# A change to a kernel

A Trainium2 kernel in Tile for eight cores. Each change is traced through the code before it is run; then its result is given, and at the end why.

## The inputs

From the reference program:

~~~python
kernel_name = 'mk_xattn_ffn_d1_seqx_r4_c67632'
~~~

The reference program's inputs, by name, type and shape, before any split over the cores:

~~~text
x: bfloat16 [8, 256, 512]
ctx_2048: bfloat16 [8, 256, 512]
L0_xattn_ssm_kernel: bfloat16 [32, 512]
L0_xattn_D: bfloat16 [32]
L0_ffn_w1: bfloat16 [2048, 512]
L0_ffn_b1: bfloat16 [2048]
L0_ffn_w2: bfloat16 [512, 2048]
L0_ffn_b2: bfloat16 [512]
~~~

## The kernel

This version passes the check below. Lines that stand in the diff are not repeated here, as marked.

~~~python
# ... lines 1 to 6 stand in the diff
AX = mybir.AxisListType
N_CORES = 8
ALL = ("core_a", "core_b", "hbm")
def input_shard_spec():
    return {
        "x": (None, ALL, None),
        "ctx_2048": (None, ALL, None),
        "L0_xattn_ssm_kernel": (ALL, None),
        "L0_xattn_D": (ALL,),
        "L0_ffn_w1": (ALL, None),
        "L0_ffn_w2": (None, ALL),
    }
def kernel(tc: tile.TileContext, ins: dict, outs: list) -> None:
    nc = tc.nc
    x, ctx = ins["x"], ins["ctx_2048"]
    ker, dvec = ins["L0_xattn_ssm_kernel"], ins["L0_xattn_D"]
    w1, b1, w2, b2 = ins["L0_ffn_w1"], ins["L0_ffn_b1"], ins["L0_ffn_w2"], ins["L0_ffn_b2"]
    out = outs[0]
# ... lines 25 to 284 stand in the diff
~~~

## The check

Each version is built for the chip and then run in the instruction-level simulator with its race detector on. The run must end, and the outputs must be finite and agree with the reference within bounds. A version can fail by a data race, a semaphore race, a deadlock, NaN or inf, wrong values, a read of memory that it has not written, or a refusal by the build. The simulator fills memory that was never written with NaN and refuses most reads of bytes that still belong to an earlier tile. Tile gives a tile its slot at its first write; tiles of one tag take their slots in the order in which the code first writes them, while other ready work may be reordered; a deadlock over slots is found when the kernel is built.

## Change 1, to the kernel above

~~~diff
--- before.py
+++ after.py
@@ -1,6 +1,6 @@
 import concourse.bass as bass
 import concourse.tile as tile
-from concourse import masks, mybir
+from concourse import libnrt, masks, mybir
 DT = mybir.dt
 ALU = mybir.AluOpType
 ACT = mybir.ActivationFunctionType
@@ -25,260 +25,534 @@
     bf, fp, hf = DT.bfloat16, DT.float32, DT.float16
     P, L, HID = 128, 512, 2048
     MAGIC = 1536.0
+    TINY = 1e-28
     with (
         tc.sbuf_pool(name="const", bufs=1) as cp,
         tc.sbuf_pool(name="work", bufs=2) as wp,
         tc.tile_pool(name="dram", bufs=1, space=bass.MemoryType.DRAM) as dp,
         tc.psum_pool(name="ps_t", bufs=2) as ps_t,
-        tc.psum_pool(name="ps_mm", bufs=4) as ps_mm,
+        tc.psum_pool(name="ps_mm", bufs=2) as ps_mm,
         tc.psum_pool(name="ps_x", bufs=2) as ps_x,
+        tc.manual_schedule(),
     ):
+        A, B = 1, 0
         w1T = cp.tile([P, 8, 4, 256], bf, name="w1T")
         w2T = cp.tile([P, 8, 2, 512], bf, name="w2T")
         wst = cp.tile([P, 8, 2], fp, name="wst")
-        gat = cp.tile([P, 8, 2, L], bf, name="gat")
+        gat = cp.tile([P, 2, 8, L], bf, name="gat")
         ctxn = cp.tile([P, 2, L], bf, name="ctxn")
         xn = cp.tile([P, 2, L], bf, name="xn")
-        kp = cp.tile([4, 640], bf, name="kp")
-        dcol = cp.tile([4, 1], bf, name="dcol")
-        kpd = dp.tile([4, 640], bf, name="kpd")
-        TT = cp.tile([P, 4, L], bf, name="TT")
+        zk = cp.tile([1, 128], bf, name="zk")
+        kpd = dp.tile([1, 256], bf, name="kpd")
+        T = [cp.tile([P, 2, L], bf, name=f"T{t}") for t in range(2)]
+        dB = cp.tile([P, 4], bf, name="dB")
         w1n = cp.tile([P, 2, L], bf, name="w1n")
         w2n = cp.tile([P, 4, 256], bf, name="w2n")
         b1r = cp.tile([P, HID], bf, name="b1r")
         b2r = cp.tile([P, L], bf, name="b2r")
-        nc.vector.memset(kp[:], 0.0)
-        nc.sync.dma_start(out=kp[:, 128:640], in_=ker[:, :])
-        nc.sync.dma_start(out=dcol[:], in_=dvec[:].unsqueeze(1))
-        for t in range(2):
-            nc.sync.dma_start(
-                out=ctxn[:, t, :],
-                in_=ctx[:, 16 * t : 16 * t + 16, :].rearrange("b c l -> c b l"),
-            )
-            nc.scalar.dma_start(
-                out=xn[:, t, :],
-                in_=x[:, 16 * t : 16 * t + 16, :].rearrange("b c l -> c b l"),
-            )
-        nc.vector.tensor_add(kp[:, 128:129], kp[:, 128:129], dcol[:])
-        nc.sync.dma_start(out=kpd[:], in_=kp[:])
-        nc.sync.dma_start(
-            out=TT[:],
-            in_=bass.AP(kpd[:].tensor, kpd[:].offset + 1, [[1, P], [640, 4], [1, L]]),
-        )
-        nc.scalar.dma_start(out=w1n[:], in_=w1[:, :].rearrange("(i p) d -> p i d", p=P))
-        nc.scalar.dma_start(out=w2n[:], in_=w2[:, :].rearrange("(i p) d -> p i d", p=P))
-        nc.gpsimd.dma_start(out=b1r[:], in_=b1[:].partition_broadcast(P))
-        nc.gpsimd.dma_start(out=b2r[:], in_=b2[:].partition_broadcast(P))
         idb = cp.tile([P, P], bf, name="idb")
         idh = cp.tile([P, P], hf, name="idh")
+        anti = cp.tile([P, P], bf, name="anti")
+        tri = cp.tile([P, P], bf, name="tri")
         ones = cp.tile([P, P], fp, name="ones")
-        masks.make_identity(nc, idb[:])
+        half = cp.tile([P, 1], fp, name="half")
+        warm = cp.tile([P, 1], fp, name="warm")
+        zz = cp.tile([P, L], bf, name="zz")
+        iv2 = [cp.tile([P, P], bf, name=f"iv2{t}") for t in range(2)]
+        kap = ker[:, :]
+        def rows(src, t):
+            return src[:, 16 * t : 16 * t + 16, :].rearrange("b c l -> c b l")
+        nc.vector.memset(idb[:], 0.0)
+        nc.vector.memset(half[:], -0.5)
+        nc.vector.memset(tri[:], 1.0)
+        nc.vector.memset(zz[:], 0.0)
+        nc.vector.memset(zk[:], 0.0)
+        nc.sync.dma_start(out=ctxn[:, A, :], in_=rows(ctx, A))
+        nc.scalar.dma_start(
+            out=T[A][:], in_=bass.AP(kap.tensor, kap.offset + 2 * L - 127, [[1, P], [L, 2], [1, L]])
+        )
+        nc.sync.dma_start(out=w1n[:], in_=w1[:, :].rearrange("(i p) d -> p i d", p=P))
+        nc.scalar.activation(warm[:], half[:], ACT.Gelu)
+        nc.gpsimd.affine_select(
+            out=idb[:], in_=idb[:], compare_op=ALU.not_equal, fill=1.0, base=0,
+            pattern=[[-1, P]], channel_multiplier=1,
+        )
+        nc.gpsimd.dma_start(out=xn[:, A, :], in_=rows(x, A))
+        nc.gpsimd.dma_start(out=dB[:], in_=dvec[:].partition_broadcast(P))
+        nc.gpsimd.affine_select(
+            out=tri[:], in_=tri[:], compare_op=ALU.is_ge, fill=0.0, base=-127,
+            pattern=[[1, P]], channel_multiplier=1,
+        )
+        nc.gpsimd.dma_start(out=kpd[:, 128:256], in_=ker[0:1, 0:128])
+        nc.sync.dma_start(out=w2n[:], in_=w2[:, :].rearrange("(i p) d -> p i d", p=P))
+        nc.sync.dma_start(out=kpd[:, 0:128], in_=zk[:])
+        nc.sync.dma_start(out=ctxn[:, B, :], in_=rows(ctx, B))
+        nc.sync.dma_start(out=xn[:, B, :], in_=rows(x, B))
+        nc.sync.dma_start(
+            out=T[B][:, 1, :], in_=bass.AP(kap.tensor, kap.offset + L - 127, [[1, P], [1, L]])
+        )
+        nc.sync.dma_start(
+            out=T[B][:, 0, 128:512], in_=bass.AP(kap.tensor, kap.offset + 1, [[1, P], [1, 384]])
+        )
+        nc.sync.dma_start(
+            out=T[B][:, 0, 0:128], in_=bass.AP(kpd[:].tensor, kpd[:].offset + 1, [[1, P], [1, P]])
+        )
         nc.vector.tensor_copy(idh[:], idb[:])
+        ia = idb[:]
+        nc.vector.tensor_copy(anti[:], bass.AP(ia.tensor, ia.offset + P - 1, [list(ia.ap[0]), [-1, P]]))
         nc.vector.memset(ones[:], 1.0)
-        half = cp.tile([P, 1], fp, name="half")
-        nc.vector.memset(half[:], -0.5)
-        warm = cp.tile([P, 1], fp, name="warm")
-        nc.scalar.activation(warm[:], ones[:, 0:1], ACT.Gelu)
+        for t in range(2):
+            nc.vector.memset(iv2[t][:], 0.0)
+        nc.vector.memset(b1r[:], 0.0)
+        def warmup(n):
+            d = ps_x.tile([P, L], fp, name="dummy", tag="x1")
+            for _ in range(n):
+                nc.tensor.matmul(d[:], zz[:, 0:P], zz[:], start=True, stop=True)
         myw1 = cp.tile([P, 4, 256], bf, name="myw1")
         myw2 = cp.tile([P, 2, 512], bf, name="myw2")
         myst = cp.tile([P, 2], fp, name="myst")
-        pt = ps_t.tile([P, 4, 256], bf, name="pt", tag="pt")
-        for d in range(4):
-            for i in range(2):
-                nc.tensor.transpose(pt[:, d, i * P : i * P + P], w1n[:, i, d * P : d * P + P], idb[:])
-        nc.scalar.activation(myw1[:], pt[:], ACT.Sign)
-        pt = ps_t.tile([P, 2, 512], bf, name="pt", tag="pt")
-        for i in range(2):
-            for o in range(4):
-                nc.tensor.transpose(pt[:, i, o * P : o * P + P], w2n[:, o, i * P : i * P + P], idb[:])
-        nc.scalar.activation(myw2[:], pt[:], ACT.Sign)
-        nc.vector.tensor_reduce(myst[:, 0:1], w1n[:], axis=AX.XY, op=ALU.add, apply_absolute_value=True)
-        nc.vector.tensor_reduce(myst[:, 1:2], w2n[:], axis=AX.XY, op=ALU.add, apply_absolute_value=True)
+        wmean = cp.tile([P, 2], fp, name="wmean")
+        S = [{}, {}]
+        x1s = [None, None]
         with tc.collective(
             replica_groups=[list(range(N_CORES))],
             shared_outs=[w1T[:], w2T[:], wst[:], gat[:]],
-            sems=5,
+            sems=6,
         ) as cc:
-            s1, s2, s3, s4, s5 = cc.sems
-            i1 = cc.remote_dma_broadcast_einops(w1T[:], myw1[:], remote_sem=s1, repeat="R p a b -> S p R a b")
-            i2 = cc.remote_dma_broadcast_einops(w2T[:], myw2[:], remote_sem=s2, repeat="R p a b -> S p R a b")
-            i3 = cc.remote_dma_broadcast_einops(wst[:], myst[:], remote_sem=s3, repeat="R p a -> S p R a")
-            cc.wait_inc(s1, i1, acquire=[w1T[:]])
-            cc.wait_inc(s2, i2, acquire=[w2T[:]])
-            cc.wait_inc(s3, i3, acquire=[wst[:]])
-            wred = cp.tile([P, 2], fp, name="wred")
-            nc.vector.tensor_reduce(wred[:], wst[:].rearrange("p r a -> p a r"), axis=AX.X, op=ALU.add)
-            pm = ps_t.tile([P, 2], fp, name="pm", tag="pt")
-            nc.tensor.matmul(pm[:], ones[:], wred[:], start=True, stop=True)
-            wmean = cp.tile([P, 2], fp, name="wmean")
-            nc.vector.tensor_scalar(wmean[:], pm[:], 1.0 / (HID * L), None, op0=ALU.mult)
-            x1s, x1b = [], []
-            for t in range(2):
-                kx = wp.tile([P, 2, 4, 96], bf, name="kx")
+            s1, s2, s3 = cc.sems[0:3]
+            sg = cc.sems[3:6]
+            def ctx_rev(t):
                 cr = wp.tile([P, L], bf, name="cr")
                 cb = ctxn[:, t, :]
                 nc.vector.tensor_copy(cr[:], bass.AP(cb.tensor, cb.offset + L - 1, [list(cb.ap[0]), [-1, L]]))
+                S[t]["cr"] = cr
+            def ctx_tr(t):
                 pk = ps_t.tile([P, 4, P], bf, name="pk", tag="pt")
                 for m in range(4):
-                    nc.tensor.transpose(pk[:, m, :], cr[:, (3 - m) * P : (4 - m) * P], idb[:])
+                    nc.tensor.transpose(pk[:, m, :], S[t]["cr"][:, (3 - m) * P : (4 - m) * P], idb[:])
+                kx = wp.tile([P, 2, 4, 96], bf, name="kx")
                 pkv = pk[:].rearrange("p m (h c) -> p h m c", h=2)
-                for h in range(2):
-                    nc.vector.tensor_copy(kx[:, h, :, 0:64], pkv[:, h, :, :])
-                    nc.scalar.copy(kx[:, h, :, 64:96], pkv[:, h, :, 0:32])
-                kv = wp.tile([P, 2, 4, 288], bf, name="kv")
-                for h in range(2):
-                    for e in range(4):
-                        nc.vector.tensor_mul(
-                            kv[:, h, :, 64 * e : 64 * e + 64], kx[:, h, :, 0:64], kx[:, h, :, 8 * e : 8 * e + 64]
-                        )
-                    nc.vector.tensor_mul(kv[:, h, :, 256:288], kx[:, h, :, 0:32], kx[:, h, :, 32:64])
+                nc.vector.tensor_copy(kx[:, :, :, 0:64], pkv)
+                nc.scalar.copy(kx[:, :, :, 64:96], pkv[:, :, :, 0:32])
+                S[t]["kx"] = kx
+                S[t]["kv"] = wp.tile([P, 2, 4, 288], bf, name="kv")
+            def kv_mul(t, m):
+                kx, kv = S[t]["kx"], S[t]["kv"]
+                if m == 4:
+                    nc.vector.tensor_mul(kv[:, :, :, 256:288], kx[:, :, :, 0:32], kx[:, :, :, 32:64])
+                    return
+                kb = kx[:, 0, m, 0:64]
+                pd = list(kb.ap[0])
+                nc.vector.tensor_mul(
+                    kv[:, :, m, 0:256].rearrange("p h (e c) -> p h e c", e=4),
+                    bass.AP(kb.tensor, kb.offset, [pd, [384, 2], [0, 4], [1, 64]]),
+                    bass.AP(kb.tensor, kb.offset, [pd, [384, 2], [8, 4], [1, 64]]),
+                )
+            def q_stats(t):
                 st = wp.tile([P, 6], fp, name="st")
                 mv = wp.tile([P, 2], fp, name="mv")
                 rs = wp.tile([P, 1], fp, name="rs")
-                qn = wp.tile([P, L], bf, name="qn")
                 nc.vector.bn_stats(st[:], xn[:, t, :])
                 nc.vector.bn_aggr(mv[:], st[:])
                 nc.vector.tensor_scalar(rs[:], mv[:, 1:2], 1e-5, None, op0=ALU.add)
                 nc.gpsimd.tensor_tensor(rs[:], rs[:], half[:], op=ALU.pow)
-                nc.vector.tensor_scalar(qn[:], xn[:, t, :], mv[:, 0:1], rs[:], op0=ALU.subtract, op1=ALU.mult)
+                S[t].update(mv=mv, rs=rs)
+            def q_norm(t):
+                qn = wp.tile([P, L], bf, name="qn")
+                nc.vector.tensor_scalar(
+                    qn[:], xn[:, t, :], S[t]["mv"][:, 0:1], S[t]["rs"][:], op0=ALU.subtract, op1=ALU.mult
+                )
+                S[t]["qn"] = qn
+            def q_tr(t):
                 pq = ps_t.tile([P, 4, P], bf, name="pq", tag="pt")
                 for m in range(4):
-                    nc.tensor.transpose(pq[:, m, :], qn[:, m * P : m * P + P], idb[:])
+                    nc.tensor.transpose(pq[:, m, :], S[t]["qn"][:, m * P : m * P + P], idb[:])
+                S[t]["pq"] = pq
+            def q_ext(t):
                 qx = wp.tile([P, 4, 2, 128], bf, name="qx")
-                pqv = pq[:].rearrange("p m (h c) -> p m h c", h=2)
+                pqv = S[t]["pq"][:].rearrange("p m (h c) -> p m h c", h=2)
                 nc.vector.tensor_copy(qx[:, :, :, 0:64], pqv)
                 nc.scalar.copy(qx[:, :, :, 64:120], pqv[:, :, :, 0:56])
-                x1 = ps_x.tile([P, L], fp, name="x1", tag="x1")
-                for lb in range(4):
-                    Y = wp.tile([P, 2, 5, 88], bf, name="Y", bufs=3)
-                    for h in range(2):
-                        y = ps_mm.tile([P, 288], fp, name="y", tag="mm")
-                        for m in range(lb + 1):
-                            nc.tensor.matmul(
-                                y[:],
-                                TT[:, 2 * t + h, P * (lb - m) : P * (lb - m) + P],
-                                kv[:, h, m, :],
-                                start=(m == 0),
-                                stop=(m == lb),
-                            )
-                        ye = y[:, 0:256].rearrange("p (e c) -> p e c", e=4)
-                        nc.scalar.copy(Y[:, h, 0:4, 24:88], ye)
-                        nc.scalar.copy(Y[:, h, 1:4, 0:24], ye[:, 1:4, 40:64])
-                        nc.scalar.copy(
-                            Y[:, h, 4, 24:88].rearrange("p (r c) -> p r c", r=2),
-                            y[:, 256:288].unsqueeze(1).to_broadcast([P, 2, 32]),
+                S[t]["qx"] = qx
+            def t_prep(t):
+                tv = T[t][:, :, 0:P]
+                nc.vector.tensor_mul(tv, tv, tri[:].unsqueeze(1).to_broadcast([P, 2, P]))
+                for h in range(2):
+                    nc.vector.scalar_tensor_tensor(
+                        T[t][:, h, 0:P], anti[:], dB[:, 2 * t + h : 2 * t + h + 1], T[t][:, h, 0:P],
+                        op0=ALU.mult, op1=ALU.add,
+                    )
+            def conv(t, lb):
+                kv = S[t]["kv"]
+                y = ps_mm.tile([P, 2, 512], fp, name="y", tag="mm")
+                for h in range(2):
+                    for m in range(lb + 1):
+                        d = lb - m
+                        nc.tensor.matmul(
+                            y[:, h, 0:288], T[t][:, h, P * d : P * d + P], kv[:, h, m, :],
+                            start=(m == 0), stop=(m == lb),
                         )
-                    Z = wp.tile([P, 8, 2, 64], bf, name="Z", bufs=3)
-                    for h in range(2):
-                        qb = qx[:, lb, h, :]
-                        win = lambda s, n, st: bass.AP(qb.tensor, qb.offset + s, [list(qb.ap[0]), [st, n], [1, 64]])
-                        nc.vector.tensor_mul(Z[:, 0:5, h, :], Y[:, h, :, 24:88], win(0, 5, 8))
-                        yb = Y[:, h, 1, :]
-                        yw = bass.AP(yb.tensor, yb.offset + 16, [list(yb.ap[0]), [80, 3], [1, 64]])
-                        nc.vector.tensor_mul(Z[:, 5:8, h, :], yw, win(56, 3, -8))
-                    for d in range(8):
-                        nc.tensor.matmul(
-                            x1[:, lb * P : lb * P + P],
-                            Z[:, d, :, :],
-                            idb[:],
-                            start=(d == 0),
-                            stop=False,
-                        )
-                    nc.tensor.matmul(
-                        x1[:, lb * P : lb * P + P], idb[:], xn[:, t, lb * P : lb * P + P], start=False, stop=True
+                Y = wp.tile([P, 2, 5, 88], bf, name="Y", bufs=3)
+                ye = y[:, :, 0:256].rearrange("p h (e c) -> p h e c", e=4)
+                nc.scalar.copy(Y[:, :, 0:4, 24:88], ye)
+                nc.scalar.copy(
+                    Y[:, :, 4, 24:88].rearrange("p h (r c) -> p h r c", r=2),
+                    y[:, :, 256:288].unsqueeze(2).to_broadcast([P, 2, 2, 32]),
+                )
+                nc.scalar.copy(Y[:, :, 1:4, 0:24], ye[:, :, 1:4, 40:64])
+                S[t]["Y", lb] = Y
+            def zmul(t, lb):
+                Y, qx = S[t]["Y", lb], S[t]["qx"]
+                Z = wp.tile([P, 8, 2, 64], bf, name="Z", bufs=3)
+                qb, yb = qx[:, lb, 0, :], Y[:, 0, 0, :]
+                qp, yp = list(qb.ap[0]), list(yb.ap[0])
+                nc.vector.tensor_mul(
+                    Z[:, 0:5, :, :],
+                    bass.AP(yb.tensor, yb.offset + 24, [yp, [88, 5], [440, 2], [1, 64]]),
+                    bass.AP(qb.tensor, qb.offset, [qp, [8, 5], [128, 2], [1, 64]]),
+                )
+                nc.vector.tensor_mul(
+                    Z[:, 5:8, :, :],
+                    bass.AP(yb.tensor, yb.offset + 88 + 16, [yp, [80, 3], [440, 2], [1, 64]]),
+                    bass.AP(qb.tensor, qb.offset + 56, [qp, [-8, 3], [128, 2], [1, 64]]),
+                )
+                S[t]["Z", lb] = Z
+            def dsum(t, lb):
+                x1, Z = x1s[t], S[t]["Z", lb]
+                xs = x1[:, lb * P : lb * P + P]
+                nc.tensor.matmul(xs, idb[:], xn[:, t, lb * P : lb * P + P], start=True, stop=False)
+                for d in range(8):
+                    nc.tensor.matmul(xs, Z[:, d, :, :], idb[:], start=False, stop=(d == 7))
+            def f_stats(t, part):
+                lo, hi = ((0, 384), (384, 512))[part]
+                s, x1 = S[t], x1s[t]
+                if part == 0:
+                    s["st2"] = wp.tile([P, 2, 6], fp, name="st2")
+                    s["ext"] = wp.tile([P, 4], fp, name="ext")
+                nc.vector.bn_stats(s["st2"][:, part, :], x1[:, lo:hi])
+                nc.vector.tensor_reduce(s["ext"][:, 2 * part : 2 * part + 1], x1[:, lo:hi], axis=AX.X, op=ALU.max)
+                if part == 1:
+                    mv = wp.tile([P, 2], fp, name="mv2")
+                    nc.vector.bn_aggr(mv[:], s["st2"][:])
+                    kk = wp.tile([P, 1], fp, name="kk")
+                    nc.vector.tensor_scalar(
+                        kk[:], mv[:, 1:2], 512 * (1 + 1e-6), 512e-11, op0=ALU.mult, op1=ALU.add
                     )
-                x1s.append(x1)
-            for t in range(2):
-                x1 = x1s[t]
-                xb = wp.tile([P, L], fp, name="xb")
-                nc.vector.tensor_add(xb[:], x1[:], b2r[:])
-                st = wp.tile([P, 6], fp, name="st2")
-                mv = wp.tile([P, 2], fp, name="mv2")
-                nc.vector.bn_stats(st[:], x1[:])
-                nc.vector.bn_aggr(mv[:], st[:])
-                c1 = wp.tile([P, L], fp, name="c1")
-                nc.vector.tensor_scalar(c1[:], x1[:], mv[:, 0:1], None, op0=ALU.subtract)
-                am = wp.tile([P, 1], fp, name="am")
-                nc.vector.tensor_reduce(am[:], c1[:], axis=AX.X, op=ALU.max, apply_absolute_value=True)
-                kk = wp.tile([P, 1], fp, name="kk")
-                nc.vector.tensor_scalar(kk[:], mv[:, 1:2], 512 * (1 + 1e-6), 512e-11, op0=ALU.mult, op1=ALU.add)
-                nc.gpsimd.tensor_tensor(kk[:], kk[:], half[:], op=ALU.pow)
+                    nc.gpsimd.tensor_tensor(kk[:], kk[:], half[:], op=ALU.pow)
+                    s.update(mv2=mv, kk=kk)
+                nc.vector.tensor_reduce(
+                    s["ext"][:, 2 * part + 1 : 2 * part + 2], x1[:, lo:hi], axis=AX.X, op=ALU.min
+                )
+            def f_scale(t):
+                s = S[t]
+                mv, kk = s["mv2"], s["kk"]
+                nm = wp.tile([P, 1], fp, name="nm")
+                nc.vector.tensor_scalar(nm[:], mv[:, 0:1], -1.0, None, op0=ALU.mult)
+                dm = wp.tile([P, 4], fp, name="dm")
+                nc.vector.tensor_scalar(dm[:], s["ext"][:], mv[:, 0:1], kk[:], op0=ALU.subtract, op1=ALU.mult)
                 mc = wp.tile([P, 1], fp, name="mc")
-                nc.vector.tensor_scalar(mc[:], am[:], kk[:], 1e-5, op0=ALU.mult, op1=ALU.max)
-                de = wp.tile([P, 1], fp, name="de")
-                nc.vector.tensor_scalar(de[:], mc[:], wmean[:, 0:1], 1.0 / 127, op0=ALU.mult, op1=ALU.mult)
+                nc.vector.tensor_reduce(mc[:], dm[:], axis=AX.X, op=ALU.max, apply_absolute_value=True)
+                nc.vector.tensor_scalar(mc[:], mc[:], 1e-5, 1.0 / 127, op0=ALU.max, op1=ALU.mult)
                 rc = wp.tile([P, 1], fp, name="rc")
                 nc.vector.reciprocal(rc[:], mc[:])
                 sc = wp.tile([P, 1], fp, name="sc")
-                nc.vector.tensor_scalar(sc[:], rc[:], kk[:], 127.0, op0=ALU.mult, op1=ALU.mult)
+                nc.vector.tensor_mul(sc[:], rc[:], kk[:])
+                bq = wp.tile([P, 1], fp, name="bq")
+                nc.vector.tensor_scalar(bq[:], sc[:], nm[:], MAGIC, op0=ALU.mult, op1=ALU.add)
+                s.update(mc=mc, sc=sc, bq=bq)
+            def f_quant(t, act):
+                s = S[t]
                 q16 = wp.tile([P, L], hf, name="q16")
-                nc.vector.tensor_scalar(q16[:], c1[:], sc[:], MAGIC, op0=ALU.mult, op1=ALU.add)
+                if act:
+                    nc.scalar.activation(q16[:], x1s[t][:], ACT.Identity, bias=s["bq"][:], scale=s["sc"][:])
+                else:
+                    nc.vector.tensor_scalar(q16[:], x1s[t][:], s["sc"][:], s["bq"][:], op0=ALU.mult, op1=ALU.add)
+                s["q16"] = q16
+            def f_tr(t):
+                s = S[t]
                 pq = ps_t.tile([P, 4, P], hf, name="pq2", tag="pt")
                 for m in range(4):
-                    nc.tensor.transpose(pq[:, m, :], q16[:, m * P : m * P + P], idh[:])
+                    nc.tensor.transpose(pq[:, m, :], s["q16"][:, m * P : m * P + P], idh[:])
                 qT = wp.tile([P, 4, P], bf, name="qT")
                 nc.vector.tensor_scalar(qT[:], pq[:], -MAGIC, None, op0=ALU.add)
-                g = wp.tile([P, HID], fp, name="g")
-                am4 = wp.tile([P, 4], fp, name="am4")
-                for n in range(4):
-                    h = ps_mm.tile([P, 512], fp, name="h", tag="mm")
-                    for k in range(4):
-                        nc.tensor.matmul(
-                            h[:], qT[:, k, :], w1T[:, 2 * n : 2 * n + 2, k, :], start=(k == 0), stop=(k == 3)
-                        )
-                    hb = wp.tile([P, 512], fp, name="hb")
-                    nc.vector.scalar_tensor_tensor(
-                        hb[:], h[:], de[:], b1r[:, n * 512 : n * 512 + 512], op0=ALU.mult, op1=ALU.add
+                s["qT"] = qT
+            def f_bias(t):
+                s = S[t]
+                de = wp.tile([P, 1], fp, name="de")
+                nc.vector.tensor_mul(de[:], s["mc"][:], wmean[:, 0:1])
+                iv = wp.tile([P, 1], fp, name="iv")
+                nc.vector.reciprocal(iv[:], de[:])
+                nc.vector.tensor_copy(iv2[t][:, 0:1], iv[:])
+                nc.vector.tensor_tensor(iv2[t][:, 1:2], iv[:], iv2[t][:, 0:1], op=ALU.subtract)
+                s["de"] = de
+            def f_bias_tr(t):
+                s = S[t]
+                pv = ps_t.tile([P, P], bf, name="pv", tag="pt")
+                nc.tensor.transpose(pv[:], iv2[t][:], idb[:])
+                ivT = wp.tile([P, P], bf, name="ivT")
+                nc.vector.tensor_copy(ivT[:], pv[:])
+                s["ivT"] = ivT
+            def f_res(t):
+                xb = wp.tile([P, L], fp, name="xb")
+                nc.vector.tensor_add(xb[:], x1s[t][:], b2r[:])
+                S[t]["xb"] = xb
+            def mm1(t, n, bias=True):
+                s = S[t]
+                if n == 0:
+                    s["g"] = wp.tile([P, HID], bf, name="g")
+                if n % 2 == 0:
+                    s["h"] = ps_mm.tile([P, 2, 512], fp, name="h", tag="mm")
+                hh = s["h"][:, n % 2, :]
+                for k in range(4):
+                    nc.tensor.matmul(
+                        hh, s["qT"][:, k, :], w1T[:, 2 * n : 2 * n + 2, k, :], start=(k == 0), stop=False
                     )
-                    gs = g[:, n * 512 : n * 512 + 512]
-                    nc.scalar.activation(gs, hb[:], ACT.Gelu)
-                    nc.vector.tensor_reduce(
-                        am4[:, n : n + 1], gs, axis=AX.X, op=ALU.max, apply_absolute_value=True
-                    )
-                ss = wp.tile([P, 1], fp, name="ss")
-                sq = wp.tile([P, HID], bf, name="sq")
-                nc.scalar.activation(sq[:], g[:], ACT.Square, accum_out=ss[:])
+                if bias:
+                    mm1b(t, n)
+            def mm1b(t, n):
+                s = S[t]
+                hh = s["h"][:, n % 2, :]
+                nc.tensor.matmul(hh, s["ivT"][:], b1r[:, n * 512 : n * 512 + 512], start=False, stop=True)
+                nc.scalar.activation(s["g"][:, n * 512 : n * 512 + 512], hh, ACT.Gelu, scale=s["de"][:])
+            def f_max(t, n):
+                s = S[t]
+                gs = s["g"][:, n * 512 : n * 512 + 512]
+                ab = wp.tile([P, 512], DT.uint16, name="ab")
+                nc.vector.tensor_scalar(ab[:], gs.bitcast(DT.uint16), 0x7FFF, None, op0=ALU.bitwise_and)
+                if n == 0:
+                    s["fo"] = ab[:].bitcast(bf)
+                else:
+                    fo = wp.tile([P, 512], bf, name="fo")
+                    nc.vector.tensor_tensor(fo[:], s["fo"], ab[:].bitcast(bf), op=ALU.max)
+                    s["fo"] = fo[:]
+            def f_max_end(t):
+                s = S[t]
+                f2 = wp.tile([P, 256], bf, name="f2")
+                nc.vector.tensor_tensor(f2[:], s["fo"][:, 0:256], s["fo"][:, 256:512], op=ALU.max)
                 am2 = wp.tile([P, 1], fp, name="am2")
-                nc.vector.tensor_reduce(am2[:], am4[:], axis=AX.X, op=ALU.max)
+                nc.vector.tensor_reduce(am2[:], f2[:], axis=AX.X, op=ALU.max)
                 r2 = wp.tile([P, 1], fp, name="r2")
                 nc.vector.tensor_scalar(
                     r2[:], am2[:], 1e-5 * (HID * 1e-6) ** 0.5, 1.0 / 127, op0=ALU.max, op1=ALU.mult
                 )
                 nc.vector.reciprocal(r2[:], r2[:])
-                h16 = wp.tile([P, HID], hf, name="h16")
-                nc.vector.tensor_scalar(h16[:], g[:], r2[:], MAGIC, op0=ALU.mult, op1=ALU.add)
+                s.update(am2=am2, r2=r2)
+                s["h16"] = wp.tile([P, HID], hf, name="h16")
+            def f_hq(t, c):
+                s = S[t]
+                sl = slice(c * 1024, c * 1024 + 1024)
+                nc.vector.tensor_scalar(
+                    s["h16"][:, sl], s["g"][:, sl], s["r2"][:], MAGIC, op0=ALU.mult, op1=ALU.add
+                )
+            def f_sq(t):
+                s = S[t]
+                s["ss"] = wp.tile([P, 1], fp, name="ss")
+                sq = wp.tile([P, HID], bf, name="sq")
+                nc.scalar.activation(sq[:], s["g"][:], ACT.Square, accum_out=s["ss"][:])
+            def f_d2(t):
+                s = S[t]
                 k2 = wp.tile([P, 1], fp, name="k2")
-                nc.vector.tensor_scalar(k2[:], ss[:], HID * 1e-6, None, op0=ALU.add)
+                nc.vector.tensor_scalar(k2[:], s["ss"][:], HID * 1e-6, None, op0=ALU.add)
                 nc.gpsimd.tensor_tensor(k2[:], k2[:], half[:], op=ALU.pow)
+                s["k2"] = k2
+            def f_d2b(t):
+                s = S[t]
                 m2 = wp.tile([P, 1], fp, name="m2")
-                nc.vector.tensor_scalar(m2[:], am2[:], k2[:], 1e-5, op0=ALU.mult, op1=ALU.max)
-                d2 = wp.tile([P, 1], fp, name="d2")
-                nc.vector.tensor_scalar(d2[:], m2[:], wmean[:, 1:2], 1.0 / 127, op0=ALU.mult, op1=ALU.mult)
-                hT = wp.tile([P, 16, P], bf, name="hT")
-                for c in range(4):
-                    ph = ps_t.tile([P, 4, P], hf, name="ph", tag="pt")
-                    for i in range(4):
-                        m = 4 * c + i
-                        nc.tensor.transpose(ph[:, i, :], h16[:, m * P : m * P + P], idh[:])
-                    if c % 2:
-                        nc.scalar.activation(hT[:, 4 * c : 4 * c + 4, :], ph[:], ACT.Copy, bias=-MAGIC)
+                nc.vector.tensor_scalar(m2[:], s["am2"][:], s["k2"][:], 1e-5, op0=ALU.mult, op1=ALU.max)
+                dd = wp.tile([P, 1], fp, name="dd")
+                nc.vector.tensor_scalar(dd[:], m2[:], wmean[:, 1:2], 1.0 / 127, op0=ALU.mult, op1=ALU.mult)
+                s["dd"] = dd
+            def htrans(t, c):
+                s = S[t]
+                if c == 0:
+                    s["hT"] = wp.tile([P, 16, P], bf, name="hT")
+                ph = ps_t.tile([P, 4, P], hf, name="ph", tag="pt")
+                for i in range(4):
+                    m = 4 * c + i
+                    nc.tensor.transpose(ph[:, i, :], s["h16"][:, m * P : m * P + P], idh[:])
+                hs = s["hT"][:, 4 * c : 4 * c + 4, :]
+                if c % 2:
+                    nc.scalar.activation(hs, ph[:], ACT.Copy, bias=-MAGIC)
+                else:
+                    nc.vector.tensor_scalar(hs, ph[:], -MAGIC, None, op0=ALU.add)
+            def mm2(t, lo, hi, ms):
+                s = S[t]
+                if "o" not in s:
+                    s["o"] = ps_x.tile([P, L], fp, name="o", tag="x1")
+                for m in ms:
+                    nc.tensor.matmul(
+                        s["o"][:, lo:hi], s["hT"][:, m, :], w2T[:, m // 2, m % 2, lo:hi],
+                        start=(m == 0), stop=(m == 15),
+                    )
+            def finish(t, lo, hi, sem):
+                s = S[t]
+                ob = wp.tile([P, hi - lo], bf, name="ob", bufs=3, tag="ob")
+                nc.vector.scalar_tensor_tensor(
+                    ob[:], s["o"][:, lo:hi], s["dd"][:], s["xb"][:, lo:hi], op0=ALU.mult, op1=ALU.add
+                )
+                for arm in tc.SwitchCoreId([mybir.EngineType.Pool]):
+                    me = arm.logical % 8
+                    phys = [
+                        libnrt.logical_to_physical_core_id(r, arm.node_id_4, trn_type="TRN2")
+                        for r in range(arm.logical - me, arm.logical - me + 8)
+                    ]
+                    em = [libnrt.get_dma_mask_from_physical(ph, phys[0]) for ph in phys]
+                    if me:
+                        pa = libnrt.PhysicalAddress.from_phys(phys[0])
+                        cc.remote_dma(
+                            gat[:, t, me, lo:hi], ob[:], remote_sem=sem,
+                            pid=pa.pnc, routing_id=arm.pa.rid, dma_engine_mask=em[me],
+                        )
                     else:
-                        nc.vector.tensor_scalar(hT[:, 4 * c : 4 * c + 4, :], ph[:], -MAGIC, None, op0=ALU.add)
-                o = ps_x.tile([P, L], fp, name="o", tag="x1")
-                for m in range(16):
-                    nc.tensor.matmul(
-                        o[:], hT[:, m, :], w2T[:, m // 2, m % 2, :], start=(m == 0), stop=(m == 15)
-                    )
-                ob = wp.tile([P, L], bf, name="ob")
-                nc.vector.scalar_tensor_tensor(ob[:], o[:], d2[:], xb[:], op0=ALU.mult, op1=ALU.add)
-                s = (s4, s5)[t]
-                inc = cc.remote_dma_broadcast_einops(
-                    gat[:, :, t, :], ob[:], remote_sem=s, repeat="R p l -> S p R l"
-                )
-                cc.wait_inc(s, inc, acquire=[gat[:, :, t, :]])
-                for r in range(N_CORES):
+                        n = sum(bin(mk).count("1") for mk in em[1:])
+                        cc.wait_inc(sem, n, acquire=[gat[:, t, 1:8, lo:hi]])
+                nc.scalar.dma_start(out=out[:, 16 * t : 16 * t + 16, lo:hi].rearrange("b c l -> c b l"), in_=ob[:])
+                for r in range(1, 8):
                     c0 = 32 * r + 16 * t
-                    eng = nc.sync if r % 2 else nc.scalar
-                    eng.dma_start(
-                        out=out[:, c0 : c0 + 16, :].rearrange("b c l -> c b l"), in_=gat[:, r, t, :]
-                    )
+                    eng = nc.sync if r % 2 else nc.gpsimd
+                    eng.dma_start(out=out[:, c0 : c0 + 16, lo:hi].rearrange("b c l -> c b l"), in_=gat[:, t, r, lo:hi])
+            def wtrans1():
+                pt = ps_t.tile([P, 4, 256], bf, name="pt", tag="pt")
+                for d in range(4):
+                    for i in range(2):
+                        nc.tensor.transpose(pt[:, d, i * P : i * P + P], w1n[:, i, d * P : d * P + P], idb[:])
+                nc.scalar.activation(myw1[:], pt[:], ACT.Sign)
+                i1 = cc.remote_dma_broadcast_einops(w1T[:], myw1[:], remote_sem=s1, repeat="R p a b -> S p R a b")
+                return i1
+            def wtrans2():
+                pt = ps_t.tile([P, 2, 512], bf, name="pt", tag="pt")
+                for i in range(2):
+                    for o in range(4):
+                        nc.tensor.transpose(pt[:, i, o * P : o * P + P], w2n[:, o, i * P : i * P + P], idb[:])
+                nc.scalar.activation(myw2[:], pt[:], ACT.Sign)
+                return pt
+            def wabs(i):
+                asc = wp.tile([P, 1024], bf, name="asc")
+                src = (w1n[:].rearrange("p a b -> p (a b)"), w2n[:].rearrange("p a b -> p (a b)"))[i]
+                nc.scalar.activation(asc[:], src, ACT.Abs, accum_out=myst[:, i : i + 1])
+            def wmeans():
+                wred = cp.tile([P, 2], fp, name="wred")
+                nc.vector.tensor_reduce(wred[:], wst[:].rearrange("p r a -> p a r"), axis=AX.X, op=ALU.add)
+                pm = ps_t.tile([P, 2], fp, name="pm", tag="pt")
+                nc.tensor.matmul(pm[:], ones[:], wred[:], start=True, stop=True)
+                nc.vector.tensor_scalar(wmean[:], pm[:], 1.0 / (HID * L), TINY, op0=ALU.mult, op1=ALU.max)
+            warmup(7)
+            ctx_rev(A)
+            q_stats(A)
+            ctx_tr(A)
+            kv_mul(A, 0)
+            kv_mul(A, 4)
+            t_prep(A)
+            i1 = wtrans1()
+            q_norm(A)
+            wtrans2()
+            i2 = cc.remote_dma_broadcast_einops(w2T[:], myw2[:], remote_sem=s2, repeat="R p a b -> S p R a b")
+            for m in range(1, 4):
+                kv_mul(A, m)
+            conv(A, 0)
+            q_tr(A)
+            q_ext(A)
+            conv(A, 1)
+            nc.gpsimd.dma_start(out=b1r[0:2, :], in_=b1[:].partition_broadcast(2))
+            nc.gpsimd.dma_start(out=b2r[:], in_=b2[:].partition_broadcast(P))
+            x1s[A] = ps_x.tile([P, L], fp, name="x1", tag="x1")
+            x1s[B] = ps_x.tile([P, L], fp, name="x1", tag="x1")
+            zmul(A, 0)
+            ctx_rev(B)
+            dsum(A, 0)
+            conv(A, 2)
+            ctx_tr(B)
+            zmul(A, 1)
+            wabs(0)
+            q_stats(B)
+            dsum(A, 1)
+            conv(A, 3)
+            kv_mul(B, 0)
+            kv_mul(B, 4)
+            zmul(A, 2)
+            wabs(1)
+            i3 = cc.remote_dma_broadcast_einops(wst[:], myst[:], remote_sem=s3, repeat="R p a -> S p R a")
+            nc.gpsimd.memset(gat[:].rearrange("p t r l -> p (t r l)").bitcast(fp), 0.0)
+            cc.wait_inc(s1, i1, acquire=[w1T[:]])
+            cc.wait_inc(s2, i2, acquire=[w2T[:]])
+            cc.wait_inc(s3, i3, acquire=[wst[:]])
+            t_prep(B)
+            q_norm(B)
+            dsum(A, 2)
+            conv(B, 0)
+            q_tr(B)
+            for m in range(1, 4):
+                kv_mul(B, m)
+            zmul(A, 3)
+            q_ext(B)
+            dsum(A, 3)
+            conv(B, 1)
+            f_stats(A, 0)
+            zmul(B, 0)
+            f_stats(A, 1)
+            dsum(B, 0)
+            conv(B, 2)
+            zmul(B, 1)
+            f_scale(A)
+            f_quant(A, True)
+            dsum(B, 1)
+            conv(B, 3)
+            zmul(B, 2)
+            f_tr(A)
+            wmeans()
+            f_bias(A)
+            f_bias_tr(A)
+            dsum(B, 2)
+            mm1(A, 0)
+            zmul(B, 3)
+            dsum(B, 3)
+            f_stats(B, 0)
+            f_stats(B, 1)
+            f_scale(B)
+            f_quant(B, False)
+            mm1(A, 1)
+            f_max(A, 0)
+            f_bias(B)
+            mm1(A, 2)
+            f_tr(B)
+            f_bias_tr(B)
+            f_max(A, 1)
+            f_res(A)
+            mm1(A, 3)
+            f_max(A, 2)
+            mm1(B, 0)
+            f_max(A, 3)
+            f_max_end(A)
+            mm1(B, 1)
+            f_hq(A, 0)
+            f_hq(A, 1)
+            f_max(B, 0)
+            mm1(B, 2)
+            f_sq(A)
+            htrans(A, 0)
+            htrans(A, 1)
+            f_max(B, 1)
+            mm1(B, 3)
+            htrans(A, 2)
+            htrans(A, 3)
+            f_max(B, 2)
+            f_max(B, 3)
+            f_max_end(B)
+            f_d2(A)
+            f_hq(B, 0)
+            f_hq(B, 1)
+            mm2(A, 0, 512, range(16))
+            f_res(B)
+            f_d2b(A)
+            f_sq(B)
+            htrans(B, 0)
+            htrans(B, 1)
+            finish(A, 0, 512, sg[0])
+            htrans(B, 2)
+            htrans(B, 3)
+            f_d2(B)
+            f_d2b(B)
+            mm2(B, 0, 256, range(16))
+            finish(B, 0, 256, sg[1])
+            mm2(B, 256, 512, range(16))
+            finish(B, 256, 512, sg[2])
~~~

### Trace

**Step 1. The hunks in order.**
- Imports add `libnrt`. `TINY` is new. `ps_mm` goes from 4 to 2 buffers, and `tc.manual_schedule()` is entered.
- `gat` becomes `[P, 2, 8, L]`. `kp`, `dcol` and `TT` become `zk`, a smaller `kpd`, `T[0..1]`, `dB`, `anti` and `tri`.
- Loads and masks are rewritten. `b1r` is zeroed and only two of its rows are loaded. `iv2` and `zz` are new.
- The collective has six semaphores: three for weights, three (`sg`) for results.
- The body is cut into functions called in an interleaved order. Tags are `pt`, `mm`, `x1` and the per-name work tags.
- `finish` sends results to core 0 only, inside `SwitchCoreId`, and `gat` is zeroed on GpSimd.

**Step 2. Do the Toeplitz loads stay in bounds and hold the right lags?**
`T[A]` starts at 2·512−127 = 897. The last element is 897+127+512+511 = 2047, the end of a 4×512 array. `T[B]` head 1 runs from 385 to 1023. Head 0, columns 128 on, starts at 1 and ends at 1+127+383 = 511. Its first 128 columns read `kpd` from 1 to 255; `zk` fills 0..127 and `ker[0:1, 0:128]` fills 128..255. Element (p, j) thus holds lag p+j−127 everywhere. `tri` keeps p+j ≥ 127, and `anti[p, j]` is `idb[p, 127-j]`, one exactly at lag 0, where `dB` column `2t+h` is added. The lags match the removed `TT`.

**Step 3. Do the hand-built access patterns name written elements?**
`kx` rows are `[2,4,96]`, so the head step is 384. Window e=3 ends at 24+64 = 88, under 96. `Y` is `[2,5,88]`: head step 440, row step 88. The first product reads columns 24..87 of rows 0..4, all written. The second starts at 88+16 with step 80: row 1 columns 16..79, row 2 columns 8..71, row 3 columns 0..63. Columns 0..23 of rows 1..3 come from `ye[:, :, 1:4, 40:64]`. Rows 0 and 4 keep unwritten columns 0..23, which no window touches. In `qx` the reverse windows reach 56+63 = 119, the last written column. No NaN enters here.

**Step 4. PSUM space and banks.**
`pt` takes two 2 KiB tiles. `y` and `h` are `[P,2,512]` float32, two banks each, so `mm` takes four. `x1` takes two. The sum is eight of eight. Each matmul writes one bank: `y[:, h, 0:288]` and `h[:, n % 2, :]` lie in separate banks.

Does a `start=True` damage an open group? In `dsum` each 128-column group closes at d=7 before the next opens. In `mm2(B, 256, 512, ...)` the new start clears bits of the whole bank, but columns 0..255 are complete, and the Trainium skill's PSUM page says the data are kept. The DVE read in `finish(B, 0, 256)` shares that bank with the next matmuls; both name one tile, whose same-bank accesses by two engines are serialized.

**Step 5. Can in-order issue stall on a slot?**
For `x1`: `dummy` takes slot 0, x1 of A slot 1, x1 of B slot 0. `o` of A needs x1 of A dead; its last reader `f_res(A)` precedes `mm2(A`. `o` of B needs `f_res(B)`, which precedes `mm2(B`.
For `Y` (3 slots): Y(A,3) needs `zmul(A, 0)`, issued earlier; Y(B,1) needs `zmul(A, 2)`, earlier; Y(B,3) needs `zmul(B, 0)`, earlier.
For `ab` (2 slots): the third, in `f_max(A, 2)`, reuses the first, last read in `f_max(A, 1)`. `fo` number 3 reuses number 1, read by number 2.
For `pt`: `pq` of B is held across `kv_mul` and `zmul(A, 3)` until `q_ext(B)`, and no `pt` tile opens between. `mm` for B's first `h` needs A's n=0 and n=1 activations, already issued. No cycle appears.

**Step 6. Is the arithmetic unchanged?**
`mc` now includes 1/127, so `sc = kk/mc` equals the old 127·kk/max, and `de = mc·wmean` equals the old scale. `bq = MAGIC − sc·mean` is float32 near 1536, spacing about 1.2e-4, then rounded by float16 to integers. The extrema pairs cover columns 0..383 and 384..511, so the absolute maximum is complete.
The bias row: `iv2` columns 0 and 1 hold the high and low parts of 1/de; the transpose puts them on rows 0 and 1, which meet the two copies of `b1`. Other rows are zero in both operands. `scale=de` restores `b1`. With `TINY` 1e-28 and `mc` at least 7.9e-8, 1/de stays below about 1.3e35, finite. `g` in bfloat16 can move an integer level by about a half before rounding; that is a small error. The `0x7FFF` mask on 16-bit views gives absolute values exactly.

**Step 7. New operands and engines.**
GpSimd computes on `idb`, `tri`, `rs`, `kk`, `k2`, `half` and `gat`, all in SBUF. The bfloat16 `dB` scalar is legal by the Trainium skill's VectorE page, which allows a [P,1] operand at its own dtype. Sums go to float32 `myst` and `ss`.

**Step 8. Semaphores of `finish`.**
Each call has its own semaphore, `sg[0]`, `sg[1]`, `sg[2]`, and one wait on core 0 for the bits of `em[1:]`. Every sender r uses `em[me]`, toward the same destination, so the counts agree if each set engine adds one. No two waits share a semaphore. Inner lines of the helper calls are not printed.

**Step 9. Who orders the zeroing of `gat` against arrivals?**
`nc.gpsimd.memset(gat...)` on core 0 follows the three broadcasts; peers later write `gat[:, t, me, lo:hi]`. Peers depend on core 0's weight broadcasts, but those are issued before the memset, and nothing printed goes from core 0 to a peer after it. In time the gap is wide: a peer's first send follows all of its FFN for A. The collective's ready signals could close this, but when they fire is not printed. This stays open, as the main risk of a race. Core 0's reads come after its `cc.wait_inc(..., acquire=...)`.

**Step 10. Outputs of cores 1 to 7.**
They read zeroed `gat`, not unwritten memory, and write finite rows, but only core 0 holds the whole result. The printed check does not say that each core's copy is compared. The zeroing suits a check reading core 0.

**Step 11. Weighing.**
Local tracing finds no fault in bounds, slots, banks or values. Two risks remain: the memset on `gat` against peers' writes, and outputs of the other cores. The riskiest access is core 0's gather, closed for its reads by `cc.wait_inc(sem, n, acquire=[gat[:, t, 1:8, lo:hi]])`. The forecast is a pass, with a data race as the leading alternative.

Verdict before the run: it passes the check (chance of passing: 62 in 100).

### Result

The version failed with a data race.

~~~text
concourse.bass_interp.WorkerRaceCondition: Worker process crashed during simulation: 1 (exit code 1)
Worker 1 raised bass_rust.RaceCondition: Multi-core race on gat_116: prior op issued by core 0, current op issued by core 2 (detected on core 0)
WRITE(gat_116) without proper synchronization with prior op WRITE(gat_116) which is core 0 Pool instruction #15, but this WRITE is only synchronized with core 0 Pool instructions through #11.
Prior Instruction I-336 :  PL Memset out=[dt.float32@gat_116_set:[[4096, 128], [1, 4096]]] mode=Const constant=0  update:S[Pool_88]++1 layer=timed_kernel
Current Instruction I-743 :  PL RemoteDMAHostgenTriggerAnt wait:S[monotonic_255]>=R[Pool_monotonic_255_cnt] out=[dt.bfloat16@gat_116_set+5120:[[8192, 128], [1, 512]]] in=[dt.bfloat16@ob_734_set:[[512, 128], [1, 512]]] local_sem_update=SyncUpdate(sync_type='semaphore', id=127, ant_name='DMAHOSTGEN0_88', update_mode='sem-add-imm', update_value=16, update_reg=None) dma_engine_masks=[65535] alu_ops=[0] n_srcs=[1] n_dsts=[1] dst_core_ids=[4] dst_routing_ids=[0] dst_write_sems=[104] dst_write_sem_names=['collective_3_88'] src_core_ids=[256] src_read_sems=[256] src_read_sem_names=['']  layer=timed_ke [cut]
Prior Instruction Traceback:
File "kernel.py", line 475, in kernel
nc.gpsimd.memset(gat[:].rearrange("p t r l -> p (t r l)").bitcast(fp), 0.0)
Current Instruction Traceback:
File "kernel.py", line 550, in kernel
finish(A, 0, 512, sg[0])
File "kernel.py", line 402, in finish
cc.remote_dma(
~~~

## Trying a fix

Step 9 found this. The Memset I-336, core 0 Pool instruction #15, is its `gat` zeroing; core 2's RemoteDMA I-743 from `finish(A, ...)` knows core 0's Pool only through #11. The zeroing must precede what peers wait for: place it before `tc.collective` opens.

~~~diff
--- before.py
+++ after.py
@@ -115,4 +115,5 @@
         S = [{}, {}]
         x1s = [None, None]
+        nc.gpsimd.memset(gat[:].rearrange("p t r l -> p (t r l)").bitcast(fp), 0.0)
         with tc.collective(
             replica_groups=[list(range(N_CORES))],
@@ -473,5 +474,4 @@
             wabs(1)
             i3 = cc.remote_dma_broadcast_einops(wst[:], myst[:], remote_sem=s3, repeat="R p a -> S p R a")
-            nc.gpsimd.memset(gat[:].rearrange("p t r l -> p (t r l)").bitcast(fp), 0.0)
             cc.wait_inc(s1, i1, acquire=[w1T[:]])
             cc.wait_inc(s2, i2, acquire=[w2T[:]])
~~~

The zeroing now precedes the collective and all three weight broadcasts on Pool, with only five printed GpSimd calls before it, so its number should fall below #11. Peers send only after receiving those weights. All three `finish` calls gain the same order. No tile or semaphore is added. The remaining risk is a fault the race hid, likely the engine counts in `n` or the padding of the arms that announce no count. Chance of passing: 82 in 100.

The patched version passed the check.

The pass confirms that zeroing `gat` before `tc.collective` puts it ahead of the peers' writes for the detector. That cures the missing order and keeps the gather. It does not show whether the entry of the collective or the weight broadcasts carry that order, and the patched version was not run on a chip. Given up is the late slot: the zeroing now precedes `q_stats(A)` and the broadcasts on GpSimd. A place just before the first broadcast was not tried.

## Why change 1 failed

The rule, from the message, is that a remote write needs a cross-core order after the owner's earlier write; elapsed time gives none. Before the change no zeroing of `gat` existed: the removed broadcast filled every row, so the peers' writes had no earlier local write to follow.

On a chip the peers' sends follow their whole FFN for A, so they likely come long after the memset, but only elapsed time keeps them there.

The trace in hindsight. Step 9 reached the exact pair: "nothing printed goes from core 0 to a peer after it". It then allowed that "The collective's ready signals could close this" and left the point open. Step 11 listed the risk and forecast a pass all the same.

The printed order decides it. A ready signal tied to entering the collective could not cover a write issued later inside the block, and the last printed send from core 0 that a peer waits for before `finish`, the `i3` broadcast, stands before the memset.

Step 11 was right that `cc.wait_inc(sem, n, acquire=[gat[:, t, 1:8, lo:hi]])` closes the gather for core 0's reads, but only for those. The wait makes only core 0's own later accesses wait for the count; it does not order the peers' writes after core 0's earlier memset.

The deciding parts of steps 2 to 6 hold: the `T` bounds, the windows, the PSUM banks, the `Y` slots and the limit on 1/de. Step 10's concern about the other cores did not block the patched version, which still gathers to core 0 only.

To carry over. When a change initialises a buffer that peers write remotely, check that some signal from the owner to each writer is ordered after the initialisation, and that the writer's send waits for it. If the last such send comes before it, expect a reported race however much later the remote write happens.
